# A change to a kernel

A Trainium2 kernel in Tile for eight cores. Each change is traced through the code before it is run; then its result is given, and at the end why.

## The inputs

From the reference program:

~~~python
kernel_name = 'mk_adj_ffn_d1_adj_r2_e0c368'
~~~

The reference program's inputs, by name, type and shape, before any split over the cores:

~~~text
x: bfloat16 [128, 64, 128]
adj: bfloat16 [64, 64]
L0_gnn_W1: bfloat16 [256, 128]
L0_gnn_b1: bfloat16 [256]
L0_gnn_g1: bfloat16 [256]
L0_gnn_be1: bfloat16 [256]
L0_gnn_W2: bfloat16 [128, 256]
L0_gnn_b2: bfloat16 [128]
L0_gnn_g2: bfloat16 [128]
L0_gnn_be2: bfloat16 [128]
L0_ffn_router_w: bfloat16 [8, 128]
L0_ffn_w1: bfloat16 [8, 341, 128]
L0_ffn_w2: bfloat16 [8, 128, 341]
L0_ffn_w3: bfloat16 [8, 341, 128]
~~~

## The kernel

This version passes the check below. Lines that stand in the diff are not repeated here, as marked.

~~~python
import concourse.bass as bass
# ... lines 2 to 7 stand in the diff
ALU = mybir.AluOpType
AX = mybir.AxisListType
ET = mybir.EngineType
EPS = 1e-5
TOK = 1024
NT = 8
E, H, C = 8, 341, 128
T, Q = 11, 31
# ... lines 16 to 366 stand in the diff
~~~

## The check

Each version is built for the chip and then run in the instruction-level simulator with its race detector on. The run must end, and the outputs must be finite and agree with the reference within bounds. A version can fail by a data race, a semaphore race, a deadlock, NaN or inf, wrong values, a read of memory that it has not written, or a refusal by the build. The simulator fills memory that was never written with NaN and refuses most reads of bytes that still belong to an earlier tile. Tile gives a tile its slot at its first write; tiles of one tag take their slots in the order in which the code first writes them, while other ready work may be reordered; a deadlock over slots is found when the kernel is built.

## Change 1, to the kernel above

~~~diff
--- before.py
+++ after.py
@@ -2,6 +2,7 @@
 import concourse.tile as tile
 from concourse import mybir
 from concourse.libnrt import PhysicalAddress, fabric_of
+from concourse.replica_groups import get_dma_mask_from_physical, logical_to_physical_core_id
 BF = mybir.dt.bfloat16
 F32 = mybir.dt.float32
 AF = mybir.ActivationFunctionType
@@ -16,351 +17,404 @@
 NG = 2
 KP = 124
 NCH = NG * T
+LAG = 8
 def input_shard_spec():
     return {"x": (("core_a", "core_b", "hbm"), None, None)}
 def kernel(tc, ins, outs):
     nc = tc.nc
-    out = outs[0]
-    x = ins["x"]
     with (
         tc.sbuf_pool(name="const", bufs=1) as cp,
         tc.sbuf_pool(name="act", bufs=4) as wp,
         tc.psum_pool(name="ps", bufs=1) as pp,
+        tc.manual_schedule(engines={ET.PE, ET.Activation, ET.DVE, ET.Pool, ET.SP}),
     ):
-        def sb(shape, dt, name, pool=cp, **kw):
-            return pool.tile(shape, dt, name=name, **kw)
-        def psg(name, dt=F32, n=512):
-            return pp.tile([128, n], dt, name=name, tag="g", bufs=6)
-        def psw(name, dt=F32, n=512):
-            return pp.tile([128, n], dt, name=name, tag="w", bufs=2)
-        x_tok = sb([128, NT, C], BF, "x_tok")
-        xr = x.rearrange("b n c -> (b n) c").rearrange("(t p) c -> p t c", p=128)
-        nc.sync.dma_start(out=x_tok[:, 0:4, :], in_=xr[:, 0:4, :])
-        nc.scalar.dma_start(out=x_tok[:, 4:8, :], in_=xr[:, 4:8, :])
-        a_bd = sb([128, 128], BF, "a_bd")
-        nc.vector.memset(a_bd[:], 0.0)
-        nc.sync.dma_start(out=a_bd[0:64, 0:64], in_=ins["adj"][:, :])
-        nc.scalar.dma_start(out=a_bd[64:128, 64:128], in_=ins["adj"][:, :])
-        w1n = sb([128, 2, 128], BF, "w1n")
-        nc.sync.dma_start(out=w1n[:], in_=ins["L0_gnn_W1"].rearrange("(j p) c -> p j c", p=128))
-        w2n = sb([128, 256], BF, "w2n")
-        nc.scalar.dma_start(out=w2n[:], in_=ins["L0_gnn_W2"][:, :])
-        bn = sb([128, 6], BF, "bn")
-        nc.sync.dma_start(out=bn[:, 0:2], in_=ins["L0_gnn_g1"].rearrange("(j p) -> p j", p=128))
-        nc.scalar.dma_start(out=bn[:, 2:4], in_=ins["L0_gnn_be1"].rearrange("(j p) -> p j", p=128))
-        nc.sync.dma_start(out=bn[:, 4:5], in_=ins["L0_gnn_g2"].rearrange("(j p) -> p j", p=128))
-        nc.scalar.dma_start(out=bn[:, 5:6], in_=ins["L0_gnn_be2"].rearrange("(j p) -> p j", p=128))
-        rwn = sb([8, 128], BF, "rwn")
-        nc.sync.dma_start(out=rwn[:], in_=ins["L0_ffn_router_w"][:, :])
-        nat = {}
-        for nm, q in (("w1", nc.sync), ("w3", nc.scalar)):
-            nat[nm] = sb([KP, NG, T * C], BF, nm + "nat")
-            q.dma_start(
-                out=nat[nm][:],
-                in_=ins["L0_ffn_" + nm].rearrange("(g e) (q t) c -> (e q) g (t c)", g=NG, t=T)
-                if False else
-                ins["L0_ffn_" + nm].rearrange("e h c -> (e h c)").rearrange("(g p f) -> p g f", g=NG, p=KP),
-            )
-        nat["w2"] = sb([C, E, H], BF, "w2nat")
-        nc.sync.dma_start(out=nat["w2"][:], in_=ins["L0_ffn_w2"].rearrange("e c h -> c e h"))
-        epsc = sb([128, 1], F32, "epsc")
-        nc.vector.memset(epsc[:], EPS)
-        def rsqrt_eps(dst, src, bias):
-            nc.scalar.activation(dst, src, AF.Sqrt, bias=bias, scale=1.0)
-            nc.vector.reciprocal(dst, dst)
-        ones_f = sb([128, 128], F32, "ones_f")
-        id_f = sb([128, 128], F32, "id_f")
-        nc.gpsimd.memset(ones_f[:], 1.0)
-        nc.gpsimd.affine_select(out=id_f[:], in_=ones_f[:], compare_op=ALU.is_equal, fill=0.0, base=0,
-                                pattern=[[-1, 128]], channel_multiplier=1)
-        ident = sb([128, 128], BF, "ident")
-        nc.vector.tensor_copy(ident[:], id_f[:])
-        cmat = sb([128, 128], BF, "cmat")
-        nc.vector.tensor_scalar(cmat[:], id_f[:], -1.0 / C, None, ALU.add)
-        jmat = sb([128, 128], BF, "jmat")
-        nc.vector.memset(jmat[:], 1.0 / C)
-        sel4 = sb([32, 8, 4], F32, "sel4")
-        sel2 = sb([16, 8, 2], F32, "sel2")
-        selr4 = sb([32, 4], F32, "selr4")
-        selr2 = sb([16, 2], F32, "selr2")
-        nc.gpsimd.affine_select(out=sel4[:], in_=ones_f[0:32, 0:32].rearrange("p (r s) -> p r s", s=4),
-                                compare_op=ALU.is_equal, fill=0.0, base=0,
-                                pattern=[[-4, 8], [-1, 4]], channel_multiplier=1)
-        nc.gpsimd.affine_select(out=sel2[:], in_=ones_f[0:16, 0:16].rearrange("p (r s) -> p r s", s=2),
-                                compare_op=ALU.is_equal, fill=0.0, base=0,
-                                pattern=[[-2, 8], [-1, 2]], channel_multiplier=1)
-        nc.vector.tensor_reduce(selr4[:], sel4[:].rearrange("p r s -> p s r"), AX.X, ALU.add)
-        nc.vector.tensor_reduce(selr2[:], sel2[:].rearrange("p r s -> p s r"), AX.X, ALU.add)
-        nc.vector.tensor_scalar_mul(selr4[:], selr4[:], 0.125)
-        nc.vector.tensor_scalar_mul(selr2[:], selr2[:], 0.125)
-        bnf = sb([128, 6], F32, "bnf")
-        nc.vector.tensor_copy(bnf[:], bn[:])
-        a32 = sb([128, 128], F32, "a32")
-        nc.vector.tensor_add(a32[:], a_bd[:], id_f[:])
-        aT_ps = psw("aT_ps")
-        nc.tensor.matmul(aT_ps[:, 0:128], lhsT=a_bd[:], rhs=ident[:], start=True, stop=True)
-        asym = sb([128, 128], F32, "asym")
-        adg = sb([128, 128], F32, "adg")
-        nc.vector.tensor_tensor(asym[:], a32[:], aT_ps[:, 0:128], ALU.add)
-        nc.vector.tensor_tensor(adg[:], a_bd[:], id_f[:], ALU.mult)
-        nc.vector.tensor_tensor(asym[:], asym[:], adg[:], ALU.subtract)
-        deg = sb([128, 1], F32, "deg")
-        nc.vector.tensor_reduce(deg[:], asym[:], AX.X, ALU.add)
-        dinv = sb([128, 1], F32, "dinv")
-        nc.scalar.activation(dinv[:], deg[:], AF.Sqrt)
-        nc.vector.reciprocal(dinv[:], dinv[:])
-        ahs = sb([128, 128], F32, "ahs")
-        nc.vector.tensor_scalar(ahs[:], a32[:], dinv[:, 0:1], None, ALU.mult)
-        ahT_ps = psw("ahT_ps")
-        nc.tensor.transpose(ahT_ps[:, 0:128], ahs[:], id_f[:])
-        ahT = sb([128, 128], BF, "ahT")
-        nc.vector.tensor_scalar(ahT[:], ahT_ps[:, 0:128], dinv[:, 0:1], None, ALU.mult)
-        wt_ps = psw("wt_ps", BF, 1024)
+        body(tc, nc, ins, outs[0], cp, wp, pp)
+def body(tc, nc, ins, out, cp, wp, pp):
+    V, S, G, PE = nc.vector, nc.scalar, nc.gpsimd, nc.tensor
+    group = [list(range(8))]
+    def sb(shape, dt, name, pool=cp, **kw):
+        return pool.tile(shape, dt, name=name, **kw)
+    def psg(name, dt=F32, n=512):
+        return pp.tile([128, n], dt, name=name, tag="g", bufs=6)
+    def psw(name, dt=F32, n=512):
+        return pp.tile([128, n], dt, name=name, tag="w", bufs=2)
+    x_tok = sb([128, NT, C], BF, "x_tok")
+    xr = ins["x"].rearrange("b n c -> (b n) c").rearrange("(t p) c -> p t c", p=128)
+    a_bd = sb([128, 128], BF, "a_bd")
+    V.memset(a_bd[:], 0.0)
+    nc.sync.dma_start(out=x_tok[:, 0:4, :], in_=xr[:, 0:4, :])
+    S.dma_start(out=a_bd[0:64, 0:64], in_=ins["adj"][:, :])
+    nc.sync.dma_start(out=x_tok[:, 4:8, :], in_=xr[:, 4:8, :])
+    S.dma_start(out=a_bd[64:128, 64:128], in_=ins["adj"][:, :])
+    nat = {nm: sb([KP, NG, T * C], BF, nm + "nat") for nm in ("w1", "w3")}
+    nat["w2"] = sb([C, E, H], BF, "w2nat")
+    for nm in ("w1", "w3"):
+        nc.sync.dma_start(
+            out=nat[nm][:],
+            in_=ins["L0_ffn_" + nm].rearrange("e h c -> (e h c)").rearrange("(g p f) -> p g f", g=NG, p=KP))
+    nc.sync.dma_start(out=nat["w2"][:], in_=ins["L0_ffn_w2"].rearrange("e c h -> c e h"))
+    ones_f = sb([128, 128], F32, "ones_f")
+    id_f = sb([128, 128], F32, "id_f")
+    G.memset(ones_f[:], 1.0)
+    G.affine_select(out=id_f[:], in_=ones_f[:], compare_op=ALU.is_equal, fill=0.0, base=0,
+                    pattern=[[-1, 128]], channel_multiplier=1)
+    w1n = sb([128, 2, 128], BF, "w1n")
+    w2n = sb([128, 256], BF, "w2n")
+    rwn = sb([8, 128], BF, "rwn")
+    bn = sb([128, 6], BF, "bn")
+    G.dma_start(out=w1n[:], in_=ins["L0_gnn_W1"].rearrange("(j p) c -> p j c", p=128))
+    G.dma_start(out=w2n[:], in_=ins["L0_gnn_W2"][:, :])
+    G.dma_start(out=bn[:, 0:2], in_=ins["L0_gnn_g1"].rearrange("(j p) -> p j", p=128))
+    G.dma_start(out=bn[:, 2:4], in_=ins["L0_gnn_be1"].rearrange("(j p) -> p j", p=128))
+    G.dma_start(out=bn[:, 4:5], in_=ins["L0_gnn_g2"].rearrange("(j p) -> p j", p=128))
+    G.dma_start(out=bn[:, 5:6], in_=ins["L0_gnn_be2"].rearrange("(j p) -> p j", p=128))
+    G.dma_start(out=rwn[:], in_=ins["L0_ffn_router_w"][:, :])
+    sel = sb([64, 64, Q], BF, "sel")
+    G.tensor_copy(sel[:], id_f[0:64, 0:64].unsqueeze(2).to_broadcast([64, 64, Q]))
+    epsc = sb([128, 1], F32, "epsc")
+    V.memset(epsc[:], EPS)
+    warm = sb([128, 1], F32, "warm")
+    S.activation(warm[:], epsc[:], AF.Sqrt)
+    jmat = sb([128, 1], BF, "jmat")
+    V.memset(jmat[:], 1.0 / C)
+    onec = sb([128, 1], BF, "onec")
+    V.memset(onec[:], 1.0)
+    ident = sb([128, 128], BF, "ident")
+    V.tensor_copy(ident[:], id_f[:])
+    offd = sb([128, 128], F32, "offd")
+    V.tensor_scalar(offd[:], id_f[:], -1.0, 1.0, ALU.mult, ALU.add)
+    cmat = sb([128, 128], BF, "cmat")
+    V.tensor_scalar(cmat[:], id_f[:], -1.0 / C, None, ALU.add)
+    st = sb([128, NT, 6], F32, "st")
+    mv = sb([128, NT, 2], F32, "mv")
+    rstd = sb([128, NT], F32, "rstd")
+    nmr = sb([128, NT], F32, "nmr")
+    xh = sb([128, NT, C], BF, "xh")
+    def ln_stats(t):
+        V.bn_stats(st[:, t, :], x_tok[:, t, :])
+    def ln_aggr(t):
+        V.bn_aggr(mv[:, t, :], st[:, t, :])
+    def ln_sqrt(hf):
+        sl = slice(4 * hf, 4 * hf + 4)
+        S.activation(rstd[:, sl], mv[:, sl, 1], AF.Sqrt, bias=epsc[:, 0:1], scale=1.0)
+    def ln_rec(hf):
+        sl = slice(4 * hf, 4 * hf + 4)
+        V.reciprocal(rstd[:, sl], rstd[:, sl])
+        V.scalar_tensor_tensor(nmr[:, sl], mv[:, sl, 0], -1.0, rstd[:, sl], ALU.mult, ALU.mult)
+    def ln_apply(t, eng):
+        if eng is S:
+            S.activation(xh[:, t, :], x_tok[:, t, :], AF.Identity, bias=nmr[:, t:t + 1], scale=rstd[:, t:t + 1])
+        else:
+            V.tensor_scalar(xh[:, t, :], x_tok[:, t, :], mv[:, t, 0:1], rstd[:, t:t + 1], ALU.subtract, ALU.mult)
+    for t in range(4):
+        ln_stats(t)
+    for t in range(4):
+        ln_aggr(t)
+    ln_sqrt(0)
+    a32 = sb([128, 128], F32, "a32")
+    V.tensor_tensor(a32[:], a_bd[:], id_f[:], ALU.add)
+    junk = sb([128, 128], F32, "junk")
+    rsum = sb([128, 1], F32, "rsum")
+    V.scalar_tensor_tensor(junk[:], a_bd[:], 1.0, offd[:], ALU.mult, ALU.mult, accum_out=rsum[:])
+    dg = psw("dg")
+    PE.matmul(dg[:, 0:1], lhsT=a_bd[:], rhs=onec[:], start=True, stop=False)
+    PE.matmul(dg[:, 0:1], lhsT=ident[:], rhs=onec[:], start=False, stop=True)
+    dinv = sb([128, 1], F32, "dinv")
+    S.activation(dinv[:], dg[:, 0:1], AF.Sqrt, bias=rsum[:, 0:1], scale=1.0)
+    ln_rec(0)
+    V.reciprocal(dinv[:], dinv[:])
+    ahs = sb([128, 128], F32, "ahs")
+    V.tensor_scalar(ahs[:], a32[:], dinv[:, 0:1], None, ALU.mult)
+    ahT_ps = psw("ahT_ps")
+    PE.transpose(ahT_ps[:, 0:128], ahs[:], id_f[:])
+    ln_apply(2, S)
+    ln_apply(3, S)
+    for t in range(4, 8):
+        ln_stats(t)
+        ln_aggr(t)
+    ln_sqrt(1)
+    ln_apply(0, V)
+    ln_apply(1, V)
+    ahT = sb([128, 128], BF, "ahT")
+    V.tensor_scalar(ahT[:], ahT_ps[:, 0:128], dinv[:, 0:1], None, ALU.mult)
+    ln_rec(1)
+    ln_apply(6, S)
+    ln_apply(7, S)
+    ln_apply(4, V)
+    ln_apply(5, V)
+    wt_ps = psw("wt_ps", BF, 1024)
+    for j in range(2):
+        PE.transpose(wt_ps[:, j * 128:(j + 1) * 128], w1n[:, j, :], ident[:])
+    for j in range(2):
+        PE.transpose(wt_ps[:, 256 + j * 128:256 + (j + 1) * 128], w2n[:, j * 128:(j + 1) * 128], ident[:])
+    PE.transpose(wt_ps[:, 512:520], rwn[:], ident[0:8, 0:8])
+    w12T = sb([128, 520], BF, "w12T")
+    V.tensor_copy(w12T[:], wt_ps[:, 0:520])
+    aggT = sb([128, TOK], BF, "aggT")
+    for hf in range(2):
+        ag = psg(f"ag{hf}")
+        for t in range(4):
+            PE.matmul(ag[:, t * 128:(t + 1) * 128], lhsT=xh[:, hf * 4 + t, :], rhs=ahT[:], start=True, stop=True)
+        if hf == 0:
+            S.copy(aggT[:, 0:512], ag[:])
+        else:
+            V.tensor_copy(aggT[:, 512:1024], ag[:])
+    wT = {"w1": sb([128, NCH, KP], BF, "w1T"), "w3": sb([128, NCH, KP], BF, "w3T"), "w2": sb([KP, NCH, C], BF, "w2T")}
+    tp_n = [0]
+    def wtrans(nm, j0, eng):
+        n = min(8, NCH - j0)
+        ps = psw(f"tp{tp_n[0]}", BF, 1024)
+        tp_n[0] += 1
+        w, rows = (C, KP) if nm == "w2" else (KP, 128)
+        for i in range(n):
+            g, t = divmod(j0 + i, T)
+            if nm == "w2":
+                PE.transpose(ps[0:KP, i * w:(i + 1) * w], nat["w2"][:, 4 * g:4 * g + 4, t:T * (Q - 1) + t + 1:T], ident[:])
+            else:
+                PE.transpose(ps[:, i * w:(i + 1) * w], nat[nm][:, g, t * C:(t + 1) * C], ident[0:KP, 0:KP])
+        d = wT[nm][:, j0:j0 + n, :].rearrange("p a b -> p (a b)")
+        (S.copy if eng is S else V.tensor_copy)(d, ps[0:rows, 0:n * w])
+    h_ps = [[None, None], [None, None]]
+    st1 = sb([128, 2, 2, 6], F32, "st1")
+    for nh in range(2):
         for j in range(2):
-            nc.tensor.transpose(wt_ps[:, j * 128:(j + 1) * 128], w1n[:, j, :], ident[:])
-            nc.tensor.transpose(wt_ps[:, 256 + j * 128:256 + (j + 1) * 128], w2n[:, j * 128:(j + 1) * 128], ident[:])
-        nc.tensor.transpose(wt_ps[:, 512:520], rwn[:], ident[0:8, 0:8])
-        w12T = sb([128, 520], BF, "w12T")
-        nc.scalar.copy(w12T[:], wt_ps[:, 0:520])
-        st = sb([128, NT, 6], F32, "st")
-        mv = sb([128, NT, 2], F32, "mv")
-        rstd = sb([128, NT], F32, "rstd")
-        xh = sb([128, NT, C], BF, "xh")
-        for t in range(NT):
-            nc.vector.bn_stats(st[:, t, :], x_tok[:, t, :])
-            nc.vector.bn_aggr(mv[:, t, :], st[:, t, :])
-        rsqrt_eps(rstd[:], mv[:, :, 1], epsc[:, 0:1])
-        for t in range(NT):
-            nc.vector.tensor_scalar(xh[:, t, :], x_tok[:, t, :], mv[:, t, 0:1], rstd[:, t:t + 1],
-                                    ALU.subtract, ALU.mult)
-        xT_ps = psw("xT_ps", BF, 1024)
-        for t in range(NT):
-            nc.tensor.transpose(xT_ps[:, t * 128:(t + 1) * 128], x_tok[:, t, :], ident[:])
-        xTb = sb([128, TOK], F32, "xTb")
-        nc.scalar.activation(xTb[:], xT_ps[:], AF.Identity, bias=bnf[:, 5:6], scale=1.0)
-        aggT = sb([128, TOK], BF, "aggT")
-        for hf in range(2):
-            ag = psg(f"ag{hf}")
+            p = psg(f"h{j}{nh}")
+            PE.matmul(p[:], lhsT=w12T[:, j * 128:(j + 1) * 128], rhs=aggT[:, nh * 512:(nh + 1) * 512],
+                      start=True, stop=True)
+            V.bn_stats(st1[:, j, nh, :], p[:])
+            h_ps[j][nh] = p
+    def exchange(src, n, name):
+        rcv = sb([128, 8, n], F32, name)
+        with tc.collective(replica_groups=group, shared_outs=[rcv[:]], sems=1, stream=name) as cc:
+            inc = cc.remote_dma_broadcast_einops(rcv[:], src, remote_sem=cc.sems[0], repeat="R p f -> S p R f")
+            cc.wait_inc(cc.sems[0], inc, acquire=[rcv[:]])
+        return rcv
+    wtrans("w1", 0, S)
+    r1 = exchange(st1[:].rearrange("p a b c -> p (a b c)"), 24, "bn1")
+    bnf = sb([128, 6], F32, "bnf")
+    xT = sb([128, 2, 512], BF, "xT")
+    xT_ps = psw("xT_ps", BF, 1024)
+    for t in range(NT):
+        PE.transpose(xT_ps[:, t * 128:(t + 1) * 128], x_tok[:, t, :], ident[:])
+    V.tensor_copy(bnf[:], bn[:])
+    for hf in range(2):
+        S.copy(xT[:, hf, :].rearrange("c (t p) -> c p t", t=4),
+               xT_ps[:, hf * 512:(hf + 1) * 512].rearrange("c (p t) -> c p t", t=4))
+    wtrans("w3", 0, V)
+    mv1 = sb([128, 2, 2], F32, "mv1")
+    s1 = sb([128, 2], F32, "s1")
+    sh1 = sb([128, 2], F32, "sh1")
+    nsh1 = sb([128, 2], F32, "nsh1")
+    for j in range(2):
+        V.bn_aggr(mv1[:, j, :], r1[:, :, 12 * j:12 * j + 12])
+    S.activation(s1[:], mv1[:, :, 1], AF.Sqrt, bias=epsc[:, 0:1], scale=1.0)
+    V.reciprocal(s1[:], s1[:])
+    V.tensor_tensor(s1[:], s1[:], bnf[:, 0:2], ALU.mult)
+    V.tensor_tensor(nsh1[:], mv1[:, :, 0], s1[:], ALU.mult)
+    V.tensor_tensor(sh1[:], bnf[:, 2:4], nsh1[:], ALU.subtract)
+    V.tensor_tensor(nsh1[:], nsh1[:], bnf[:, 2:4], ALU.subtract)
+    u = sb([128, 2, TOK], BF, "u")
+    for nh in range(2):
+        sl = slice(nh * 512, (nh + 1) * 512)
+        S.activation(u[:, 0, sl], h_ps[0][nh][:], AF.Relu, bias=sh1[:, 0:1], scale=s1[:, 0:1])
+        V.tensor_scalar(u[:, 1, sl], h_ps[1][nh][:], s1[:, 1:2], nsh1[:, 1:2], ALU.mult, ALU.max)
+    o_ps = []
+    ob = sb([128, 2, 512], BF, "ob")
+    st2 = sb([128, 2, 6], F32, "st2")
+    for nh in range(2):
+        p = psg(f"o{nh}")
+        for j in range(2):
+            PE.matmul(p[:], lhsT=w12T[:, 256 + j * 128:256 + (j + 1) * 128],
+                      rhs=u[:, j, nh * 512:(nh + 1) * 512], start=(j == 0), stop=(j == 1))
+        V.bn_stats(st2[:, nh, :], p[:])
+        S.copy(ob[:, nh, :].rearrange("c (t p) -> c p t", t=4), p[:].rearrange("c (p t) -> c p t", t=4))
+        o_ps.append(p)
+    r2 = exchange(st2[:].rearrange("p a b -> p (a b)"), 12, "bn2")
+    xc = []
+    for hf in range(2):
+        p = psg(f"xc{hf}")
+        PE.matmul(p[:], lhsT=cmat[:], rhs=xT[:, hf, :], start=True, stop=False)
+        xc.append(p)
+    wtrans("w1", 8, S)
+    wtrans("w3", 8, V)
+    mv2 = sb([128, 2], F32, "mv2")
+    s2 = sb([128, 1], F32, "s2")
+    t2 = sb([128, 1], F32, "t2")
+    V.bn_aggr(mv2[:], r2[:].rearrange("p a b -> p (a b)"))
+    S.activation(s2[:], mv2[:, 1:2], AF.Sqrt, bias=epsc[:, 0:1], scale=1.0)
+    V.reciprocal(s2[:], s2[:])
+    V.tensor_tensor(s2[:], s2[:], bnf[:, 4:5], ALU.mult)
+    cms = sb([128, 128], BF, "cms")
+    V.tensor_scalar(cms[:], cmat[:], s2[:, 0:1], None, ALU.mult)
+    V.scalar_tensor_tensor(t2[:], mv2[:, 0:1], s2[:, 0:1], bnf[:, 5:6], ALU.mult, ALU.subtract)
+    V.tensor_scalar_mul(t2[:], t2[:], -1.0)
+    t2b = sb([128, 1], BF, "t2b")
+    V.tensor_copy(t2b[:], t2[:])
+    ct_ps = psw("ct_ps")
+    for hf in range(2):
+        PE.matmul(xc[hf][:], lhsT=cms[:], rhs=ob[:, hf, :], start=False, stop=True)
+        if hf == 0:
+            PE.matmul(ct_ps[:, 0:1], lhsT=cmat[:], rhs=t2b[:], start=True, stop=True)
+    ct2 = sb([128, 1], F32, "ct2")
+    V.tensor_copy(ct2[:], ct_ps[:, 0:1])
+    sq = [sb([128, 512], BF, f"sq{hf}") for hf in range(2)]
+    rs = sb([128, 8], F32, "rs")
+    rb = sb([128, 8], BF, "rb")
+    xhT = sb([128, 2, 512], BF, "xhT")
+    vr = psw("vr")
+    rB = [None, None]
+    for hf in range(2):
+        S.activation(sq[hf][:], xc[hf][:], AF.Square, bias=ct2[:, 0:1], scale=1.0)
+        for t in range(4):
+            PE.matmul(vr[:, 4 * hf + t:4 * hf + t + 1], lhsT=sq[hf][:, t * 128:(t + 1) * 128], rhs=jmat[:],
+                      start=True, stop=True)
+    for hf in range(2):
+        sl = slice(4 * hf, 4 * hf + 4)
+        S.activation(rs[:, sl], vr[:, sl], AF.Sqrt, bias=epsc[:, 0:1], scale=1.0)
+        with nc.allow_low_precision("scale of a bf16 activation"):
+            V.reciprocal(rb[:, sl], rs[:, sl])
+        rB[hf] = psg(f"rB{hf}")
+        for t in range(4):
+            PE.matmul(rB[hf][:, t * 128:(t + 1) * 128], lhsT=rb[:, 4 * hf + t:4 * hf + t + 1].to_broadcast([128, 128]),
+                      rhs=ident[:], start=True, stop=True)
+    zb = sb([128, 1], F32, "zb")
+    S.activation(zb[:], rs[:, 7:8], AF.Silu, scale=0.0)
+    rBs = sb([128, 2, 512], F32, "rBs")
+    for hf in range(2):
+        S.copy(rBs[:, hf, :], rB[hf][:])
+        V.scalar_tensor_tensor(xhT[:, hf, :], xc[hf][:], ct2[:, 0:1], rBs[:, hf, :], ALU.add, ALU.mult)
+    def small(name, n=8, dt=F32):
+        return sb([128, 8, n], dt, name)
+    def gates_logits():
+        lg = psw("lg")
+        for i in range(8):
+            PE.matmul(lg[:, i * 8:(i + 1) * 8], lhsT=xhT[:, i // 4, (i % 4) * 128:(i % 4 + 1) * 128],
+                      rhs=w12T[:, 512:520], start=True, stop=True)
+        return lg
+    lgs, m8, d, th, den, ex, mk, em = (small(n) for n in ("lgs", "m8", "d", "th", "den", "ex", "mk", "em"))
+    gt = small("gt", 8, BF)
+    z, s12 = sb([128, 8, 1], F32, "z"), sb([128, 8, 1], F32, "s12")
+    bc = lambda a: a.to_broadcast([128, 8, 8])
+    def gates_a(lg):
+        V.tensor_copy(lgs[:], lg[:, 0:64].rearrange("p (t e) -> p t e", e=8))
+        for t in range(8):
+            V.max(m8[:, t, :], lgs[:, t, :])
+        V.tensor_tensor(d[:], lgs[:], bc(m8[:, :, 0:1]), ALU.subtract)
+        S.activation(th[:], d[:], AF.Tanh, bias=zb[:, 0:1], scale=0.5)
+        V.tensor_tensor(mk[:], lgs[:], bc(m8[:, :, 1:2]), ALU.is_ge)
+    def gates_b():
+        V.tensor_scalar(den[:], th[:], -1.0, 1.0, ALU.mult, ALU.add)
+        V.reciprocal(den[:], den[:])
+        V.scalar_tensor_tensor(ex[:], th[:], 1.0, den[:], ALU.add, ALU.mult)
+        V.tensor_tensor(em[:], ex[:], mk[:], ALU.mult)
+        V.tensor_reduce(z[:, :, 0], ex[:], AX.X, ALU.add)
+        V.tensor_reduce(s12[:, :, 0], em[:], AX.X, ALU.add)
+        V.scalar_tensor_tensor(s12[:], z[:], 1e-9, s12[:], ALU.mult, ALU.add)
+        V.reciprocal(s12[:], s12[:])
+        V.tensor_tensor(gt[:], em[:], bc(s12[:]), ALU.mult)
+    gB = sb([KP, 2, NG, 512], BF, "gB")
+    gtT = sb([64, 128], BF, "gtT")
+    def gates_t():
+        tp = psw("gtT_ps", BF, 1024)
+        PE.transpose(tp[0:64, 0:128], gt[:].rearrange("p t e -> p (t e)"), ident[:])
+        V.tensor_copy(gtT[:], tp[0:64, 0:128])
+    def gates_c(hf, g):
+        gp = psg(f"gp{hf}{g}")
+        for t in range(4):
+            k = (4 * hf + t) * 8 + 4 * g
+            PE.matmul(gp[0:KP, t * 128:(t + 1) * 128], lhsT=sel[:, k:k + 4, :].rearrange("p a b -> p (a b)"),
+                      rhs=gtT[:], start=True, stop=True)
+        S.copy(gB[:, hf, g, :], gp[0:KP, :])
+    x1T = sb([128, 2, 512], BF, "x1T")
+    def resid(hf):
+        G.tensor_scalar(x1T[:, hf, :], ob[:, hf, :], s2[:, 0:1], t2[:, 0:1], ALU.mult, ALU.add)
+        G.tensor_tensor(x1T[:, hf, :], x1T[:, hf, :], xT[:, hf, :], ALU.add)
+    y = {}
+    vv, hg = {}, {}
+    def up(hf, j):
+        p1 = psg(f"p1_{hf}_{j}")
+        PE.matmul(p1[0:KP, :], lhsT=wT["w1"][:, j, :], rhs=xhT[:, hf, :], start=True, stop=True)
+        p3 = psg(f"p3_{hf}_{j}")
+        PE.matmul(p3[0:KP, :], lhsT=wT["w3"][:, j, :], rhs=xhT[:, hf, :], start=True, stop=True)
+        s = sb([KP, 512], BF, "s", wp)
+        S.activation(s[:], p1[0:KP, :], AF.Silu)
+        v = sb([KP, 512], BF, "v", wp, bufs=12)
+        V.tensor_tensor(v[:], p3[0:KP, :], s[:], ALU.mult)
+        vv[hf, j] = v
+    def gate(hf, j):
+        w = sb([KP, 512], BF, "hgt", wp, bufs=12)
+        eng = V if (22 * hf + j) % 5 in (1, 3) else G
+        eng.tensor_tensor(w[:], vv.pop((hf, j))[:], gB[:, hf, j // T, :], ALU.mult)
+        hg[hf, j] = w
+    def down(hf, j, t):
+        PE.matmul(y[hf][:, t * 128:(t + 1) * 128], lhsT=hg[hf, j][:, t * 128:(t + 1) * 128], rhs=wT["w2"][:, j, :],
+                  start=(j == 0 and t == 0), stop=False, skip_group_check=True)
+    def down_x(hf, t):
+        PE.matmul(y[hf][:, t * 128:(t + 1) * 128], lhsT=x1T[:, hf, t * 128:(t + 1) * 128], rhs=ident[:],
+                  start=False, stop=True, skip_group_check=True)
+    gath = sb([128, 8, 2, 512], BF, "gath")
+    rank0 = lambda arm: arm.logical - arm.logical % 8
+    def finish(hf):
+        yo = sb([128, 512], BF, f"yo{hf}")
+        S.copy(yo[:], y[hf][:])
+        with tc.collective(replica_groups=group, shared_outs=[gath[:]], sems=1, stream=f"out{hf}") as cc:
+            for arm in tc.SwitchCoreId([ET.Pool], n=128):
+                r = arm.logical % 8
+                dst = PhysicalAddress.from_phys(logical_to_physical_core_id(rank0(arm)))
+                if r == 0:
+                    cc.wait_entry_barrier(synchronizes=[gath[:]])
+                    cc.wait_inc(cc.sems[0], sum(
+                        get_dma_mask_from_physical(logical_to_physical_core_id(arm.logical + k), arm.pa.phys).bit_count()
+                        for k in range(1, 8)), acquire=[gath[:]])
+                else:
+                    cc.remote_dma(gath[:, r, hf, :], yo[:], remote_sem=cc.sems[0], pid=dst.pnc, routing_id=dst.rid,
+                                  dma_engine_mask=get_dma_mask_from_physical(arm.pa.phys, dst.phys))
+        o = out.rearrange("b n c -> (b n) c").rearrange("(r h p t) c -> h p r (t c)", r=8, h=2, t=4)[hf]
+        nc.sync.dma_start(out=o[:, 0:1, :], in_=yo[:].unsqueeze(1))
+        nc.sync.dma_start(out=o[:, 1:8, :], in_=gath[:, 1:8, hf, :])
+    seq = [(hf, j) for hf in range(2) for j in range(NCH)]
+    y[0] = pp.tile([128, 512], F32, name="y0", tag="w", bufs=2)
+    for i, (hf, j) in enumerate(seq):
+        up(hf, j)
+        if i == 0:
+            lg = gates_logits()
+            gates_a(lg)
+        if i == 1:
+            gates_b()
+            wtrans("w2", 0, V)
+        if i == 2:
+            wtrans("w1", 16, S)
+            gates_t()
+            gates_c(0, 0)
+        if i == 3:
+            gate(0, 0)
+            gates_c(0, 1)
+            wtrans("w3", 16, V)
+        if i > 3:
+            gate(*seq[i - 3])
+        if i == 6:
+            wtrans("w2", 8, V)
+            resid(0)
+        if i == 8:
+            wtrans("w2", 16, V)
+            gates_c(1, 0)
+            gates_c(1, 1)
+        if i == 12:
+            resid(1)
+        if i >= LAG:
+            k = seq[i - LAG]
+            if k == (1, 0):
+                y[1] = pp.tile([128, 512], F32, name="y1", tag="w", bufs=2)
             for t in range(4):
-                nc.tensor.matmul(ag[:, t * 128:(t + 1) * 128], lhsT=xh[:, hf * 4 + t, :], rhs=ahT[:],
-                                 start=True, stop=True)
-            if hf == 0:
-                nc.vector.tensor_copy(aggT[:, 0:512], ag[:])
-            else:
-                nc.scalar.copy(aggT[:, 512:1024], ag[:])
-        h_ps = [[None, None], [None, None]]
-        st1 = sb([128, 2, 2, 6], F32, "st1")
-        for nh in range(2):
-            for j in range(2):
-                p = psg(f"h{j}{nh}")
-                nc.tensor.matmul(p[:], lhsT=w12T[:, j * 128:(j + 1) * 128], rhs=aggT[:, nh * 512:(nh + 1) * 512],
-                                 start=True, stop=True)
-                nc.vector.bn_stats(st1[:, j, nh, :], p[:])
-                h_ps[j][nh] = p
-        mv1 = sb([128, 2, 2], F32, "mv1")
-        for j in range(2):
-            nc.vector.bn_aggr(mv1[:, j, :], st1[:, j, :, :].rearrange("p a b -> p (a b)"))
-        me1 = sb([128, 2, 2], F32, "me1")
-        nc.vector.tensor_copy(me1[:, 0, :], mv1[:, :, 0])
-        nc.vector.tensor_tensor(me1[:, 1, :], mv1[:, :, 0], mv1[:, :, 0], ALU.mult)
-        nc.vector.tensor_tensor(me1[:, 1, :], me1[:, 1, :], mv1[:, :, 1], ALU.add)
-        r1 = sb([32, 128], F32, "r1")
-        r2 = sb([16, 128], F32, "r2")
-        gath = sb([128, 2, 8, 512], BF, "gath")
-        group = [list(range(8))]
-        def exchange(me, n, rcv, name):
-            rt = psw(name + "_rt")
-            nc.tensor.transpose(rt[0:n, 0:128], me, id_f[:])
-            row = sb([n, 128], F32, name + "_row")
-            nc.vector.tensor_copy(row[:], rt[0:n, 0:128])
-            with tc.collective(replica_groups=group, shared_outs=[rcv[:]], sems=1, stream=name) as cc:
-                inc = cc.remote_dma_broadcast_einops(rcv[:], row[:], remote_sem=cc.sems[0], repeat="R p f -> S (R p) f")
-                cc.wait_inc(cc.sems[0], inc, acquire=[rcv[:]])
-        exchange(me1[:].rearrange("p a b -> p (a b)"), 4, r1, "bn1")
-        cb1 = psw("cb1")
-        nc.tensor.matmul(cb1[:, 0:4], lhsT=r1[:], rhs=selr4[:], start=True, stop=True)
-        s1 = sb([128, 2], F32, "s1")
-        sh1 = sb([128, 2], F32, "sh1")
-        nsh1 = sb([128, 2], F32, "nsh1")
-        c1 = sb([128, 4], F32, "c1")
-        nc.vector.tensor_copy(c1[:], cb1[:, 0:4])
-        nc.vector.tensor_tensor(nsh1[:], c1[:, 0:2], c1[:, 0:2], ALU.mult)
-        nc.vector.tensor_tensor(s1[:], c1[:, 2:4], nsh1[:], ALU.subtract)
-        rsqrt_eps(s1[:], s1[:], epsc[:, 0:1])
-        nc.vector.tensor_tensor(s1[:], s1[:], bnf[:, 0:2], ALU.mult)
-        nc.vector.tensor_tensor(nsh1[:], c1[:, 0:2], s1[:], ALU.mult)
-        nc.vector.tensor_tensor(nsh1[:], nsh1[:], bnf[:, 2:4], ALU.subtract)
-        nc.vector.tensor_scalar_mul(sh1[:], nsh1[:], -1.0)
-        u = sb([128, 2, TOK], BF, "u")
-        for nh in range(2):
-            sl = slice(nh * 512, (nh + 1) * 512)
-            nc.scalar.activation(u[:, 0, sl], h_ps[0][nh][:], AF.Relu, bias=sh1[:, 0:1], scale=s1[:, 0:1])
-            nc.vector.tensor_scalar(u[:, 1, sl], h_ps[1][nh][:], s1[:, 1:2], nsh1[:, 1:2], ALU.mult, ALU.max)
-        o_ps = []
-        st2 = sb([128, 2, 6], F32, "st2")
-        for nh in range(2):
-            p = psg(f"o{nh}")
-            for j in range(2):
-                nc.tensor.matmul(p[:], lhsT=w12T[:, 256 + j * 128:256 + (j + 1) * 128],
-                                 rhs=u[:, j, nh * 512:(nh + 1) * 512], start=(j == 0), stop=(j == 1))
-            nc.vector.bn_stats(st2[:, nh, :], p[:])
-            o_ps.append(p)
-        mv2 = sb([128, 2], F32, "mv2")
-        nc.vector.bn_aggr(mv2[:], st2[:].rearrange("p a b -> p (a b)"))
-        m2q = sb([128, 1], F32, "m2q")
-        nc.vector.tensor_tensor(m2q[:], mv2[:, 0:1], mv2[:, 0:1], ALU.mult)
-        nc.vector.tensor_tensor(mv2[:, 1:2], mv2[:, 1:2], m2q[:], ALU.add)
-        exchange(mv2[:], 2, r2, "bn2")
-        cb2 = psw("cb2")
-        nc.tensor.matmul(cb2[:, 0:2], lhsT=r2[:], rhs=selr2[:], start=True, stop=True)
-        c2 = sb([128, 2], F32, "c2")
-        s2 = sb([128, 1], F32, "s2")
-        t2 = sb([128, 1], F32, "t2")
-        nc.vector.tensor_copy(c2[:], cb2[:, 0:2])
-        nc.vector.tensor_tensor(t2[:], c2[:, 0:1], c2[:, 0:1], ALU.mult)
-        nc.vector.tensor_tensor(s2[:], c2[:, 1:2], t2[:], ALU.subtract)
-        rsqrt_eps(s2[:], s2[:], epsc[:, 0:1])
-        nc.vector.tensor_tensor(s2[:], s2[:], bnf[:, 4:5], ALU.mult)
-        nc.vector.tensor_scalar(t2[:], c2[:, 0:1], s2[:, 0:1], -1.0, ALU.mult, ALU.mult)
-        w1T = sb([128, NCH, KP], BF, "w1T")
-        w3T = sb([128, NCH, KP], BF, "w3T")
-        w2T = sb([KP, NCH, C], BF, "w2T")
-        k = 0
-        for dst, nm in ((w1T, "w1"), (w3T, "w3"), (w2T, "w2")):
-            for j0 in range(0, NCH, 8):
-                n = min(8, NCH - j0)
-                ps = psw(f"tp{k}", BF, 1024)
-                w = C if nm == "w2" else KP
-                rows = KP if nm == "w2" else 128
-                for i in range(n):
-                    g, t = divmod(j0 + i, T)
-                    if nm == "w2":
-                        src = nat["w2"][:, 4 * g:4 * g + 4, t:T * (Q - 1) + t + 1:T]
-                        nc.tensor.transpose(ps[0:KP, i * w:(i + 1) * w], src, ident[:])
-                    else:
-                        src = nat[nm][:, g, t * C:(t + 1) * C]
-                        nc.tensor.transpose(ps[:, i * w:(i + 1) * w], src, ident[0:KP, 0:KP])
-                d = dst[:, j0:j0 + n, :].rearrange("p a b -> p (a b)")
-                if k % 2:
-                    nc.vector.tensor_copy(d, ps[0:rows, 0:n * w])
-                else:
-                    nc.scalar.copy(d, ps[0:rows, 0:n * w])
-                k += 1
-        x1T = sb([128, 2, 512], BF, "x1T")
-        xhT = sb([128, 2, 512], BF, "xhT")
-        gB = [[None] * NG for _ in range(2)]
-        def ln2(hf):
-            v1 = sb([128, 512], BF, "v1", wp, bufs=2)
-            nc.scalar.activation(v1[:], o_ps[hf][:], AF.Identity, bias=t2[:, 0:1], scale=s2[:, 0:1])
-            nc.vector.tensor_tensor(
-                x1T[:, hf, :].rearrange("c (t p) -> c p t", t=4),
-                v1[:].rearrange("c (p t) -> c p t", t=4),
-                xTb[:, hf * 512:(hf + 1) * 512].rearrange("c (p t) -> c p t", t=4), ALU.add)
-            xc = psg(f"xc{hf}")
-            nc.tensor.matmul(xc[:], lhsT=cmat[:], rhs=x1T[:, hf, :], start=True, stop=True)
-            sq = sb([128, 512], BF, "sq", wp, bufs=2)
-            nc.scalar.activation(sq[:], xc[:], AF.Square)
-            vr = psw(f"vr{hf}")
-            for t in range(4):
-                nc.tensor.matmul(vr[:, t:t + 1], lhsT=sq[:, t * 128:(t + 1) * 128], rhs=jmat[:, 0:1],
-                                 start=True, stop=True)
-            rs = sb([128, 4], F32, "rs", wp, bufs=2)
-            nc.scalar.activation(rs[:], vr[:, 0:4], AF.Sqrt, bias=epsc[:, 0:1], scale=1.0)
-            rb = sb([128, 4], BF, "rb", wp, bufs=2)
-            with nc.allow_low_precision("scale of a bf16 activation"):
-                nc.vector.reciprocal(rb[:], rs[:])
-            rB = psg(f"rB{hf}")
-            for t in range(4):
-                nc.tensor.matmul(rB[:, t * 128:(t + 1) * 128], lhsT=rb[:, t:t + 1].to_broadcast([128, 128]),
-                                 rhs=ident[:], start=True, stop=True)
-            rBs = sb([128, 512], F32, "rBs", wp, bufs=2)
-            nc.scalar.copy(rBs[:], rB[:])
-            nc.vector.tensor_tensor(xhT[:, hf, :], xc[:], rBs[:], ALU.mult)
-        def gates(hf):
-            lg = psw(f"lg{hf}")
-            for t in range(4):
-                nc.tensor.matmul(lg[:, t * 8:(t + 1) * 8], lhsT=xhT[:, hf, t * 128:(t + 1) * 128],
-                                 rhs=w12T[:, 512:520], start=True, stop=True)
-            lgs = sb([128, 4, 8], F32, "lgs", wp, bufs=2)
-            nc.vector.tensor_copy(lgs[:], lg[:, 0:32].rearrange("p (t e) -> p t e", e=8))
-            m8 = sb([128, 4, 8], F32, "m8", wp, bufs=2)
-            for t in range(4):
-                nc.vector.max(m8[:, t, :], lgs[:, t, :])
-            d = sb([128, 4, 8], F32, "d", wp, bufs=2)
-            bc = lambda a: a.to_broadcast([128, 4, 8])
-            nc.vector.tensor_tensor(d[:], lgs[:], bc(m8[:, :, 0:1]), ALU.subtract)
-            th = sb([128, 4, 8], F32, "th", wp, bufs=2)
-            nc.scalar.activation(th[:], d[:], AF.Tanh, scale=0.5)
-            den = sb([128, 4, 8], F32, "den", wp, bufs=2)
-            nc.vector.tensor_scalar(den[:], th[:], -1.0, 1.0, ALU.mult, ALU.add)
-            ex = sb([128, 4, 8], F32, "ex", wp, bufs=2)
-            nc.vector.reciprocal(den[:], den[:])
-            nc.vector.scalar_tensor_tensor(ex[:], th[:], 1.0, den[:], ALU.add, ALU.mult)
-            mk = sb([128, 4, 8], F32, "mk", wp, bufs=2)
-            nc.vector.tensor_tensor(mk[:], lgs[:], bc(m8[:, :, 1:2]), ALU.is_ge)
-            em = sb([128, 4, 8], F32, "em", wp, bufs=2)
-            nc.vector.tensor_tensor(em[:], ex[:], mk[:], ALU.mult)
-            z = sb([128, 4], F32, "z", wp, bufs=2)
-            nc.vector.tensor_reduce(z[:], ex[:], AX.X, ALU.add)
-            s12 = sb([128, 4], F32, "s12", wp, bufs=2)
-            nc.vector.tensor_reduce(s12[:], em[:], AX.X, ALU.add)
-            nc.vector.scalar_tensor_tensor(s12[:], z[:], 1e-9, s12[:], ALU.mult, ALU.add)
-            nc.vector.reciprocal(s12[:], s12[:])
-            gt = sb([128, 4, 8, Q], BF, "gt", wp, bufs=2)
-            for t in range(4):
-                nc.vector.tensor_scalar(gt[:, t], em[:, t, :].unsqueeze(2).to_broadcast([128, 8, Q]),
-                                        s12[:, t:t + 1], None, ALU.mult)
-            for g in range(NG):
-                gp = psw(f"gp{hf}{g}")
+                down(*k, t)
+            if k == (0, NCH - 1):
                 for t in range(4):
-                    nc.tensor.matmul(gp[0:KP, t * 128:(t + 1) * 128],
-                                     lhsT=gt[:, t, 4 * g:4 * g + 4, :].rearrange("p a b -> p (a b)"), rhs=ident[:],
-                                     start=True, stop=True)
-                gB[hf][g] = sb([KP, 512], BF, f"gB{hf}{g}")
-                nc.scalar.copy(gB[hf][g][:], gp[0:KP, :])
-        LAG = 3
-        def moe(hf):
-            y = pp.tile([128, 512], F32, name=f"y{hf}", tag="w", bufs=2)
-            for t in range(4):
-                nc.tensor.matmul(y[:, t * 128:(t + 1) * 128], lhsT=x1T[:, hf, t * 128:(t + 1) * 128], rhs=ident[:],
-                                 start=(t == 0), stop=False, skip_group_check=True)
-            hg = {}
-            def up(j):
-                g = j // T
-                p1 = psg(f"p1_{hf}_{j}")
-                nc.tensor.matmul(p1[0:KP, :], lhsT=w1T[:, j, :], rhs=xhT[:, hf, :], start=True, stop=True)
-                p3 = psg(f"p3_{hf}_{j}")
-                nc.tensor.matmul(p3[0:KP, :], lhsT=w3T[:, j, :], rhs=xhT[:, hf, :], start=True, stop=True)
-                s = sb([KP, 512], BF, "s", wp)
-                nc.scalar.activation(s[:], p1[0:KP, :], AF.Silu)
-                v = sb([KP, 512], BF, "v", wp)
-                nc.vector.tensor_tensor(v[:], p3[0:KP, :], s[:], ALU.mult)
-                w = sb([KP, 512], BF, "hgt", wp)
-                eng = nc.vector if j % 8 in (1, 4, 6) else nc.gpsimd
-                eng.tensor_tensor(w[:], v[:], gB[hf][g][:], ALU.mult)
-                hg[j] = w
-            def down(j):
-                for t in range(4):
-                    nc.tensor.matmul(y[:, t * 128:(t + 1) * 128], lhsT=hg[j][:, t * 128:(t + 1) * 128],
-                                     rhs=w2T[:, j, :], start=False, stop=(j == NCH - 1 and t == 3),
-                                     skip_group_check=True)
-            for j in range(NCH):
-                up(j)
-                if j >= LAG:
-                    down(j - LAG)
-            for j in range(NCH - LAG, NCH):
-                down(j)
-            yo = sb([128, 512], BF, f"yo{hf}")
-            nc.scalar.copy(yo[:], y[:])
-            with tc.collective(replica_groups=group, shared_outs=[gath[:, hf]], sems=1, stream=f"out{hf}") as cc:
-                inc = cc.remote_dma_broadcast_einops(gath[:, hf], yo[:], remote_sem=cc.sems[0],
-                                                     repeat="R p f -> S p R f")
-                cc.wait_inc(cc.sems[0], inc, acquire=[gath[:, hf]])
-            dst = out.rearrange("b n c -> (b n) c").rearrange("(r h p t) c -> h p r (t c)", r=8, h=2, t=4)[hf]
-            nc.sync.dma_start(out=dst, in_=gath[:, hf])
-        ln2(0)
-        gates(0)
-        ln2(1)
-        gates(1)
-        moe(0)
-        moe(1)
+                    down_x(0, t)
+                finish(0)
+    for i in (1, 2, 3):
+        gate(1, NCH - 4 + i)
+    for t in range(4):
+        for j in range(NCH - LAG, NCH):
+            down(1, j, t)
+        down_x(1, t)
+    finish(1)
~~~

### Trace

1. The hunks, in order.
 - Imports: two core-id helpers. New `LAG = 8`. `tc.manual_schedule` now covers all five engines.
 - Front end: loads are spread over queues. The degree comes from `dg` plus `rsum`. LN1 is split over S and V.
 - Exchanges: raw `bn_stats` records go into `r1 [128,8,24]` and `r2 [128,8,12]`.
 - LN2: `xc` accumulates `cmat` on `xT` and `cms` on `ob`, with `ct2` as its offset.
 - Gates: one pass over 8 token tiles, then `sel`/`gtT` matmuls into `gB`.
 - MoE: one sequence of 44 steps. `v` and `hgt` have 12 buffers, `y0`/`y1` are in tag `w`, and the residual is added by `down_x`.
 - Output: `finish` sends `yo` to rank 0's `gath [128,8,2,512]` instead of broadcasting it.

2. Degree. The old value was the row sum of a+I plus a transposed, less the diagonal of a. The new `dg` is the column sum plus 1 (`ident` on `onec`). `rsum` sums `a_bd` times `offd`, and `offd` is 1 minus the identity. Their sum is colsum + 1 + offdiagonal rowsum, the same number. `dg` opens with `start=True` and adds with `start=False`, with no other group in its bank between. Equal.

3. Tag `w`, two slots, in first-write order: dg, ahT_ps, wt_ps, tp0, xT_ps, tp1, tp2, tp3, ct_ps, vr, lg, w2-0, w1-16, gtT_ps, w3-16, w2-8, w2-16, y0, y1. Does the early `y[0] = pp.tile(...)` hold a slot? Its first write is `down(0,0,0)` at i=8, after `wtrans("w2", 16, V)` of the same trip, so it does not. From i=8 to i=29 no other `w` tile is written. `y1` starts at i=30 and takes the slot that the w2-16 copy released. At i=2, gtT_ps needs w2-0 read; that V copy was issued at i=1. No reader is queued behind its own writer's successor.

4. Tag `g`, six slots: ag0, ag1, h00, h10, h01, h11 fill them. o0/o1 take the ag slots after the two `aggT` copies. xc0/xc1 take h00/h10 once `u` is made, and rB0/rB1 take h01/h11. p1_0_0/p3_0_0 follow o0/o1, whose readers are `bn_stats` and the `ob` copy. At i=1 the pair takes slots among those of rB0/rB1 and xc0/xc1, whose last readers are the `rBs` copies on S and the `xhT` instructions on V, all issued earlier. In the loop each pair waits on V products and S copies of older trips. No cycle.

5. Long accumulation in `xc`. The first matmul has `start=True, stop=False`; the `cms` matmul has `start=False`. Could another `start` clear the bits between? Per the Trainium skill's PSUM page a first matmul clears only its own bank's bits in the quadrants it writes, and tp2, tp3 and ct_ps sit in other banks. The value is the centred `xT` plus the centred s2·ob. `ct2` is the centred t2, with t2 = be2 − mean·s2 after the sign flip. `Square` takes bias `ct2` and `xhT` adds it. Correct.

6. Exchange counts. `st1` flattens as (j, nh, 6), so `12 * j:12 * j + 12` picks one j. `r1[:, :, 12*j:...]` gives 8×12 values to `bn_aggr`, while `r2` is flattened to 96. Whether `bn_aggr` accepts the three-dimensional view is not shown by these lines; by content it is 16 records of six. All records have equal counts.

7. Gates. `zb` is Silu of 0·rs, which is 0, and it is written before Tanh uses it. `sel[:, k:k+4, :]` is [64,124] = KP columns, and row index t·8+e matches the transpose of `gt [128,(t e)]`. For hf=1, t=3, g=1, k = 60, so the slice is 60:64, in bounds. `gB` has [KP,2,NG,512], indexed by `j // T`: j=0..10 gives 0, j=11..21 gives 1. Both g of half 0 are ready by i=3, and half 1 is made at i=8. Its first gate (1,0) runs at i=25.

8. Loop counts.
 - `gate(0,0)` is at i=3, then `seq[i-3]` from i=4, ending at seq[40] = (1,18). The tail gives 18+i = 19, 20, 21. Complete.
 - `down` runs seq[0] at i=8 to seq[35] = (1,13) at i=43, and the tail covers 14..21. Complete.
 - Live `hgt` peaks near 8 of 12 and live `v` near 4 of 12.
 - w1/w3 chunks 16..21 are written at i=2 and 3, before `up(0,16)`. w2 chunks precede their `down`.
 - Only j=0, t=0 has `start`. It clears the bank's bits, so the other three column blocks overwrite first and then add. Right.

9. Pool work. `resid` reads SBUF `ob`, `xT`, `s2`, `t2` and its own `x1T` only, and `gate` on G reads `v` and `gB`. Neither touches PSUM, and PSUM is closed to GpSimd. `x1T` halves are written at i=6 and 12, before the `down_x` calls.

10. `finish`. On r≠0, Pool executes `remote_dma` of slot r. On r=0 it waits the entry barrier and then the sum of the senders' mask bit counts. Sender and receiver both build the mask from (sender, rank 0), so the counts agree mask for mask. Could rank 0's Pool block for ever at `finish(0)`? The senders' `out0` takes its data from their own `y0`, and nothing after rank 0's wait feeds it. The two halves have separate streams and semaphores. Rank 0's later read is held by `acquire=[gath[:]]`.

11. What do ranks 1 to 7 store? `nc.sync.dma_start(out=o[:, 1:8, :], in_=gath[:, 1:8, hf, :])` is outside the switch, so it runs there too. No core sends to their `gath`, so they copy fill bytes into seven eighths of their own `out`. Rank 0 has all eight rows: row 0 from `yo`, rows 1..7 received. So the outputs differ between cores. Which core's `out` is compared is not in the printed lines. The code treats rank 0 as the owner of the result, and rank 0's copy is complete.

12. Space: `v` and `hgt` add 16 KiB per partition and `sel` under 4 KiB, while other tiles shrink. The total is far below 208 KiB.

13. Weighing. Schedule, slots, banks, arithmetic and counts all close. The riskiest access is step 11's read of unreceived `gath` on ranks 1 to 7. It fails as NaN only if those copies are inspected. Next is the three-dimensional `bn_aggr` operand. For rank 0 the closing line is `cc.wait_inc(..., acquire=[gath[:]])`. The forecast is a pass, with NaN on the other ranks as the main alternative.

Verdict before the run: it passes the check (chance of passing: 63 in 100).

### Result

The version read memory that it had not written, or went out of bounds.

~~~text
concourse.bass_interp.WorkerFailure: Worker process crashed during simulation: 2 (exit code 1), 3 (exit code 1), 4 (exit code 1), 5 (exit code 1), 6 (exit code 1), 7 (exit code 1)
Worker 2 raised RuntimeError: Attempt to read data for sbuf tensor gath_407 (id: 80) accessed memory that's uninitialized
(The other workers' errors are in this exception's `raised`, and on stderr.)
~~~

## Trying a fix

Step 11 found this fault: worker 2's uninitialized `gath_407` is the unreceived `gath` stored by every core. A repair must supply all eight rows everywhere; skipping the store would leave seven `out` tensors incomplete. Restoring only the output broadcast mends both halves.

~~~diff
--- before.py
+++ after.py
@@ -353,24 +353,14 @@
         PE.matmul(y[hf][:, t * 128:(t + 1) * 128], lhsT=x1T[:, hf, t * 128:(t + 1) * 128], rhs=ident[:],
                   start=False, stop=True, skip_group_check=True)
-    gath = sb([128, 8, 2, 512], BF, "gath")
-    rank0 = lambda arm: arm.logical - arm.logical % 8
+    gath = sb([128, 2, 8, 512], BF, "gath")
     def finish(hf):
         yo = sb([128, 512], BF, f"yo{hf}")
         S.copy(yo[:], y[hf][:])
-        with tc.collective(replica_groups=group, shared_outs=[gath[:]], sems=1, stream=f"out{hf}") as cc:
-            for arm in tc.SwitchCoreId([ET.Pool], n=128):
-                r = arm.logical % 8
-                dst = PhysicalAddress.from_phys(logical_to_physical_core_id(rank0(arm)))
-                if r == 0:
-                    cc.wait_entry_barrier(synchronizes=[gath[:]])
-                    cc.wait_inc(cc.sems[0], sum(
-                        get_dma_mask_from_physical(logical_to_physical_core_id(arm.logical + k), arm.pa.phys).bit_count()
-                        for k in range(1, 8)), acquire=[gath[:]])
-                else:
-                    cc.remote_dma(gath[:, r, hf, :], yo[:], remote_sem=cc.sems[0], pid=dst.pnc, routing_id=dst.rid,
-                                  dma_engine_mask=get_dma_mask_from_physical(arm.pa.phys, dst.phys))
+        with tc.collective(replica_groups=group, shared_outs=[gath[:, hf]], sems=1, stream=f"out{hf}") as cc:
+            inc = cc.remote_dma_broadcast_einops(gath[:, hf], yo[:], remote_sem=cc.sems[0],
+                                                 repeat="R p f -> S p R f")
+            cc.wait_inc(cc.sems[0], inc, acquire=[gath[:, hf]])
         o = out.rearrange("b n c -> (b n) c").rearrange("(r h p t) c -> h p r (t c)", r=8, h=2, t=4)[hf]
-        nc.sync.dma_start(out=o[:, 0:1, :], in_=yo[:].unsqueeze(1))
-        nc.sync.dma_start(out=o[:, 1:8, :], in_=gath[:, 1:8, hf, :])
+        nc.sync.dma_start(out=o, in_=gath[:, hf])
     seq = [(hf, j) for hf in range(2) for j in range(NCH)]
     y[0] = pp.tile([128, 512], F32, name="y0", tag="w", bufs=2)
~~~

Every core receives eight slices of `gath[:, hf]`, and its store waits through `acquire` for the returned count of 16. The half-major shape keeps each destination contiguous, and `gath` keeps its 16 KiB per partition. The form is that of the passing version. The new risks are the broadcasts under the five-engine manual schedule, and a value error or race elsewhere that the crash hid. Both weigh lightly, since the `bn1` and `bn2` exchanges use the same form. Chance of passing: 82 in 100.

The patched version passed the check.

The run confirms that a broadcast filling `gath[:, hf]` on every core removes the unwritten read and agrees with the reference; the patched version was not run on a chip. It cures the fault and gives up the gather to rank 0. "stored by every core" is loose: rank 0's slots 1..7 were received. "must supply all eight rows everywhere" is unproven: confining the `gath` store to rank 0 also ends the read, and no printed line says which `out` is compared.

## Why change 1 failed

By the stated check, a store's read of memory that nothing has written fails by itself, whatever becomes of its destination. The message lists workers 2 to 7 and quotes worker 2; by the code rank 7 (worker 8) runs the same store, and the message does not show why worker 8 is not listed. Before the change `remote_dma_broadcast_einops` filled `gath[:, hf]` on every core ahead of the store.

On a chip the same store would, likely, copy leftover SBUF bytes into rows of `out` on cores 1 to 7; rank 0's result would be untouched. If only rank 0's `out` is used, only the checker objects.

The trace in hindsight. Step 11 found the very read: "No core sends to their `gath`, so they copy fill bytes into seven eighths of their own `out`." It then treated the matter as one of which core's `out` is compared, and step 13 said it "fails as NaN only if those copies are inspected". The page's own check lists "a read of memory that it has not written" as a failure in itself, so this failure followed from step 11. The patched version's pass does not settle which core's `out` counts, since its broadcast fills the rows on all of them.

Step 10 misdescribes the wait: it speaks of Pool waiting on rank 0. `cc.wait_inc` without `block_collective=True` itself holds no engine; rank 0's later accesses to `gath` wait for the count. Its conclusion, no hang there, does not depend on that.

Step 13 names `cc.wait_inc(..., acquire=[gath[:]])` as closing the risk for rank 0, which is right, but the seven other cores run the same store without that arm.

To carry over. When a broadcast becomes a gather to one rank, check every read of the receive buffer that stands outside the rank switch: on cores that receive nothing and have not written the buffer themselves, a store from it is already an unwritten read, whether or not its output is compared.
